# A change to a kernel

A Trainium2 kernel in raw Bass. Each change is traced through the code before it is run; then its result is given, and at the end why.

## The kernel

This version passes the check below. Parts that the changes do not touch are left out, as marked.

~~~python
from contextlib import ExitStack
import numpy as np
import concourse.bass as bass
from concourse import mybir
F32 = mybir.dt.float32
BF16 = mybir.dt.bfloat16
I32 = mybir.dt.int32
ALU = mybir.AluOpType
ACT = mybir.ActivationFunctionType
AX = mybir.AxisListType.X
P = 128
B, L, D = 4, 512, 256
N = B * L
T = N // P
TB = L // P
KD = D // P
H, HD = 16, 16
# ... lines 18 to 21 left out
BANK = 512
EPS = 1e-5
SCALE = HD ** -0.5
G = 4
GROUPS = B * H // G
# ... lines 27 to 29 left out
PROD = len(K_PARTS[0])
# ... lines 31 to 33 left out
HALF = HD * PROD
ONES_WORD = float(np.array([0x3F803F80], np.uint32).view(np.float32)[0])
ROW_TILE = P // 2
base = lambda h: ROW_TILE * (h % 2)
place = lambda h, half: half * (G // 2) + h // 2
# ... lines 39 to 46 left out
class Tail:
    def __init__(self, env, c, name, banks, tiles, kc, behind=0, inputs=True, copied=False, slots=None, scaled=False):
        self.env, self.tiles, self.kc, self.banks, self.behind = env, tiles, kc, banks, behind
# ... lines 50 to 53 left out
        sb, sem = env.alloc(c)
# ... lines 55 to 77 left out
        at = self.banks[which] * BANK + c % self.slots[which] * width
        return self.env.PS[:, at:at + width]
    def free(self, engine, sem, c, ring=None):
# ... lines 81 to 88 left out
    def turn(self, pe, ps, i, src):
# ... lines 90 to 179 left out
    def act_out(self, act, c):
        act.wait_ge(self.s_xT_ps, c + 1)
        ts = self.tiles(c)
        xT = self.env.xT[:, :, :].rearrange("p k (t n) -> p k t n", n=P)[:, :, ts[0]:ts[-1] + 1:ts[1] - ts[0], :]
# ... lines 184 to 188 left out
class LastChunk:
    HALVES = 2
    def __init__(self, env, tail, sem, c):
        self.env, self.tail, self.c = env, tail, c
# ... lines 193 to 207 left out
    def of(self, h):
        return slice(h * self.n, (h + 1) * self.n)
    def turned(self, h):
        at = (2 + h) * BANK
# ... lines 212 to 216 left out
    def turn(self, pe, h, i, src):
# ... lines 218 to 228 left out
    def act_in(self, act, h):
        act.wait_ge(self.s_cT_ps, h + 1)
        act.wait_ge(self.tail.s_proj, self.c)
        out, src = self.copy_in(h)
        act.activation(out, src, ACT.Copy).then_inc(self.s_cT[h], 1)
    def dve_in(self, dve, h):
        dve.wait_ge(self.s_cT_ps, h + 1)
        dve.wait_ge(self.tail.s_proj, self.c)
        out, src = self.copy_in(h)
        dve.tensor_copy(out, src).then_inc(self.s_cT[h], 1)
# ... lines 239 to 246 left out
    def dve_stats(self, dve, h):
# ... lines 248 to 250 left out
        dve.tensor_tensor(tail.r[:, 0, u, :], self.proj(h).rearrange("p (t n) -> p t n", t=self.n), self.x(h),
                          ALU.add).then_inc(self.s_r, 1)
# ... lines 253 to 260 left out
        dve.tensor_scalar(tail.ve[:, 0, u], tail.mv[:, 0, u, 1], EPS, None, ALU.add).then_inc(self.s_ve, 1)
# ... lines 262 to 278 left out
    def act_out(self, act, h):
        act.wait_ge(self.s_xT_ps, h + 1)
        ts = self.ts[h]
        xT = self.env.xT[:, :, :].rearrange("p k (t n) -> p k t n", n=P)[:, :, ts[0]:ts[-1] + 1:self.step, :]
        act.activation(xT, self.turned(h).rearrange("p (k t n) -> p k t n", k=KD, t=self.n), ACT.Copy).then_inc(self.s_xT, 1)
# ... lines 284 to 293 left out
class Split:
    def __init__(self, env, c, name, width, bias, dst, slots, ring, rope=None, width_of=None, homes=None):
        self.env, self.width, self.bias, self.dst, self.rope, self.ring = env, width, bias, dst, rope, ring
# ... lines 297 to 300 left out
        sb, sem = env.alloc(c)
# ... lines 302 to 316 left out
    def part(self, n, which):
# ... lines 318 to 320 left out
    def act_hi(self, act, n, ps):
# ... lines 322 to 324 left out
        if self.rope:
            act.wait_ge(self.s_whole, n + 1)
            act.activation(self.part(n, 0), self.whole[:, u, :], ACT.Copy).then_inc(self.s_hi, 1)
        else:
            act.wait_ge(self.s_full, n + 1)
            act.activation(self.part(n, 0), ps, ACT.Identity, bias=self.bias(n)).then_inc(self.s_hi, 1)
    def act_mid(self, act, n):
        act.wait_ge(self.s_rest, n + 1)
        act.activation(self.part(n, 1), self.rest[:, n % self.ring, 0:self.width_of(n)], ACT.Copy).then_inc(self.s_mid, 1)
    def dve_rot(self, dve, n, full, ps_a, ps_b):
# ... lines 335 to 340 left out
        dve.scalar_tensor_tensor(self.tb[:, u, :], ps_b, bb, self.rope(n)[1], ALU.add, ALU.mult).then_inc(self.s_rot, 1)
    def dve_rest(self, dve, n, ps=None):
# ... lines 343 to 349 left out
        else:
            dve.scalar_tensor_tensor(self.rest[:, u, 0:self.width_of(n)], ps, self.bias(n), self.part(n, 0),
                                     ALU.add, ALU.subtract).then_inc(self.s_rest, 1)
    def pool_whole(self, pool, n):
# ... lines 354 to 357 left out
        pool.tensor_tensor(self.whole[:, u, :], self.ta[:, n % 2, :], self.tb[:, n % 2, :], ALU.add).then_inc(self.s_whole, 1)
    def pool_lo(self, pool, n):
        u = n % self.ring
        pool.wait_ge(self.s_mid, n + 1)
        pool.tensor_tensor(self.part(n, 2), self.rest[:, u, 0:self.width_of(n)], self.part(n, 1), ALU.subtract).then_inc(self.s_lo, 1)
    def sp_out(self, sp, n):
        sp.wait_ge(self.s_lo, n + 1)
        for dst, parts in zip(self.dst(n), self.slots(n)):
            for s0, slots, j, same in slot_runs(parts):
                src = self.parts[:, n % self.ring, j:j + (1 if same else slots), 0:self.width_of(n)]
                if same:
                    src = src.to_broadcast([P, slots, self.width_of(n)])
                to = dst if len(parts) == 1 else dst[:, s0:s0 + slots, :]
                sp.dma_start(to, src).then_inc(self.s_out[n % self.ring], 16)
# ... lines 372 to 378 left out
        self.env = env
        sb, sem = env.alloc(c)
# ... lines 381 to 408 left out
        self.env = env
        sb, sem = env.alloc(c)
# ... lines 411 to 456 left out
        self.env, self.items, self.dst = env, items, dst
        sb, sem = env.alloc(c)
# ... lines 459 to 487 left out
        for i, kt in enumerate(kts):
# ... lines 489 to 493 left out
def l0_attn(nc, env):
# ... lines 495 to 502 left out
    Q_BANK = lambda c, s: (4 if c == 0 else 2) if c < 2 and s % 2 else 0
# ... lines 504 to 506 left out
    with ExitStack() as c_:
        sb, sem = env.alloc(c_)
# ... lines 509 to 513 left out
        half = sb("half", [P, 2, D], F32)
        sc = sb("sc", [P, B, B, H], F32)
        mx = sb("mx", [P, B, H], F32)
# ... lines 517 to 561 left out
        with nc.Block() as block:
# ... lines 563 to 583 left out
            def _(pe):
                def project(c, s):
# ... lines 586 to 595 left out
                    bank = lambda e: (Q_BANK(c, s) + e) * BANK
# ... lines 597 to 663 left out
                for c in range(TB):
                    ahead = c + 1 < TB
# ... lines 666 to 713 left out
            def _(act):
                for n, (dst, src) in enumerate(env.loads["a"]):
                    act.dma_start(dst, src).then_inc(s_wa if n >= 2 else s_w0, 16)
                for dst, src in env.loads["c"]:
                    act.dma_start(dst, src).then_inc(s_wc, 16)
# ... lines 719 to 741 left out
                for c in range(TB):
                    ahead = c + 1 < TB
# ... lines 744 to 779 left out
                act.activation(env.qk[:, 0:L], F_PS, ACT.Identity, bias=env.wf[:, KD * CD:KD * CD + 1]).then_inc(s_f, 1)
# ... lines 781 to 805 left out
            def _(dve):
# ... lines 807 to 811 left out
                def first_scores(v5):
                    made = 0
                    for s in range(B):
                        dve.wait_ge(s_qkv, s + 1)
                        for keys_of in range(2 if s else 1):
                            n = s if keys_of else s + 1
                            pr = prod[:, made % 2, 0:n, :].rearrange("p t (h d) -> p t h d", d=HD)
                            if keys_of:
                                q, k = v5[:, 0:n, :, 0:HD], v5[:, s, :, HD:2 * HD].unsqueeze(1).to_broadcast([P, n, H, HD])
                                to = sc[:, 0:n, s, :]
                            else:
                                q, k = v5[:, s, :, 0:HD].unsqueeze(1).to_broadcast([P, n, H, HD]), v5[:, 0:n, :, HD:2 * HD]
                                to = sc[:, s, 0:n, :]
                            made += 1
                            dve.tensor_tensor(pr, q, k, ALU.mult).then_inc(s_prod, 1)
# ... lines 827 to 829 left out
                def scores(c, v5):
                    dve.wait_ge(s_qkv, B * (c + 1))
                    for s in range(B):
                        pr = prod[:, s % 2, :, :].rearrange("p t (h d) -> p t h d", d=HD)
                        dve.tensor_tensor(pr, v5[:, s, :, 0:HD].unsqueeze(1).to_broadcast([P, B, H, HD]),
                                          v5[:, :, :, HD:2 * HD], ALU.mult).then_inc(s_prod, 1)
# ... lines 836 to 878 left out
                dve.scalar_tensor_tensor(bparts[:, :], brow[:, 1, :], env.ident[0:3, 2:3], brow[:, 0, :],
                                         ALU.mult, ALU.add).then_inc(s_bp, 1)
                for c in range(TB):
                    attend(c)
                def key_bias(n, t):
                    if n % 8 == 0:
                        dve.wait_ge(s_cx0, n)
                    dve.tensor_tensor_reduce(byc[:, n % 8, :], env.x[:, t, :], env.crow[:, 0:D], 1.0, 0.0,
                                             ALU.mult, ALU.add, cx0[:, t:t + 1]).then_inc(s_cx0, 1)
# ... lines 888 to 907 left out
def l0_xattn(nc, env):
# ... lines 909 to 913 left out
    env.logits = M_PS[:, P:P + T * E]
    with ExitStack() as c_:
        sb, sem = env.alloc(c_)
# ... lines 917 to 957 left out
        env.s_fw = sem("f_w")
        ROUNDS = ((0, 8), (8, CT))
        SPLIT = BANK // P
        bank = lambda n: PS[:, n * BANK:(n + 1) * BANK]
        with nc.Block() as block:
            @block.sync
            def _(sp):
# ... lines 965 to 971 left out
                for dst, src in env.loads["f"]:
                    sp.dma_start(dst, src).then_inc(env.s_fw, 16)
# ... lines 974 to 979 left out
            def _(pe):
# ... lines 981 to 996 left out
                def turn(t, n):
# ... lines 998 to 1011 left out
                def values(t):
                    b = t // TB
                    if t >= 1:
                        pe.wait_ge(s_z, t)
                    else:
                        pe.wait_ge(s_f, B - 1)
                    if t >= 3:
                        logits(t - 3)
                    if t % TB == 0:
                        pe.wait_ge(s_c[b], 32)
                    for n, (k0, k1) in enumerate(ROUNDS):
                        pe.wait_ge(s_pTa, 2 * t + n + 1)
                        for kt in range(k0, k1):
                            rows = ctx_rows(kt)
                            last = pe.matmul(M_PS[:, 0:P], ctx_sb[0:rows, b, kt, :], pT[0:rows, t % 2, kt, :],
                                             start=(kt == 0), stop=(kt == CT - 1))
                    last.then_inc(s_zps, 1)
# ... lines 1029 to 1113 left out
            def _(dve):
# ... lines 1115 to 1125 left out
                def shift(t):
                    dve.wait_ge(s_sps, t + 1)
                    dve.tensor_reduce(mxs[:, t:t + 1], S_PS[:, 0:CTX], AX, ALU.max).then_inc(s_mx, 1)
# ... lines 1129 to 1131 left out
                def norm(t):
# ... lines 1133 to 1137 left out
                    dve.scalar_tensor_tensor(r[:, t % 2, :], O_PS[:, 0:D], rinv[:, t:t + 1], env.x[:, t, :],
                                             ALU.mult, ALU.add).then_inc(s_r, 1)
# ... lines 1140 to 1142 left out
                    dve.tensor_scalar(ve[:, :], mv[:, 1:2], EPS, None, ALU.add).then_inc(s_ve, 1)
                    dve.wait_ge(s_rstd, t + 1)
                    dve.tensor_scalar(env.x[:, t, :], r[:, t % 2, :], mv[:, 0:1], rstd[:, 0:1],
                                      ALU.subtract, ALU.mult).then_inc(s_xn, 1)
# ... lines 1147 to 1155 left out
def l0_ffn(nc, env, hb):
    w, PS = env.w, env.PS
    R = 3
    with ExitStack() as c_:
        sb, sem = env.alloc(c_)
# ... lines 1161 to 1206 left out
        def shared_dve(dve, n):
            c, f = items[n]
            dve.wait_ge(s_sg, n + 1)
            dve.tensor_tensor(hT[:, f, c * L:(c + 1) * L], silu[:, n % 2, :],
                              PS[:, (shared_bank(n) + 1) * BANK:(shared_bank(n) + 2) * BANK],
                              ALU.mult).then_inc(s_sh, 1)
# ... lines 1213 to 1218 left out
        with ExitStack() as c2:
# ... lines 1220 to 1258 left out
            with nc.Block() as block:
                @block.sync
                def _(sp):
# ... lines 1262 to 1276 left out
                    for dst, src in env.loads["1"]:
                        sp.dma_start(dst, src).then_inc(s_l1, 16)
# ... lines 1279 to 1294 left out
                def _(pe):
                    def turn(j, u):
# ... lines 1297 to 1353 left out
                def _(act):
                    def turn(j, u):
# ... lines 1356 to 1394 left out
                def _(dve):
# ... lines 1396 to 1403 left out
                    dve.tensor_reduce(top[:, :], lg[:, :, :], AX, ALU.max).then_inc(s_top, 1)
# ... lines 1405 to 1441 left out
                    for n in range(2, ROUTE_ITEMS):
                        for t in range((n - 2) * TB, min((n - 1) * TB, T)):
                            dve.tensor_scalar(xs[:, t, :], env.x[:, t, :], sg[:, t:t + 1], None, ALU.mult).then_inc(s_xs, 1)
                        shared_dve(dve, n)
                    def hidden(j, u):
# ... lines 1447 to 1449 left out
                        dve.tensor_tensor(ht[:, u, :, :].rearrange("p f n -> p (f n)"), sgt[:, j % 2, :],
                                          GU(j)[:, F:2 * F], ALU.mult).then_inc(s_h, 1)
# ... lines 1452 to 1464 left out
                    for n, of in enumerate("sx"):
                        dve.tensor_copy(bvb(n), w[of + "_bv"].unsqueeze(2).to_broadcast([P, KD, P])).then_inc(s_bvb, 1)
# ... lines 1467 to 1471 left out
def combine_and_prepare(nc, env, hT, xs, slot, hb):
    w, PS = env.w, env.PS
    LAG, AHEAD = 4, 3
    LOADS = (6, 8, 10)
# ... lines 1476 to 1480 left out
    with ExitStack() as c_:
        _, sem = env.alloc(c_)
# ... lines 1483 to 1508 left out
        with nc.Block() as block:
# ... lines 1510 to 1574 left out
            def _(dve):
                val.init(dve)
                for c in range(STEPS):
                    if c < CHUNKS:
# ... lines 1579 to 1582 left out
                        dve.tensor_tensor(tail.r[:, u, :, :], tail.r[:, u, :, :], xs[:, 2 * c:2 * c + 2, :],
                                          ALU.add).then_inc(s_all, 1)
# ... lines 1585 to 1618 left out
class HeadBuffers:
    RING = 3
    def __init__(self, env, c, name, NK, causal, qp, kp, vp, Q=None):
        self.NK, self.causal, self.qp, self.kp, self.vp = NK, causal, qp, kp, vp
        self.LOADS = 4 + (4 if causal else 4 * PROD)
        self.ring = self.RING
        sb, _ = env.alloc(c)
        self.K = sb(name + "_K", [P, self.RING, G * NK], BF16)
        self.Q = Q if Q is not None else sb(name + "_Q", [P, self.RING, G, L], BF16)
        self.mx = sb(name + "_mx", [P, 2, G * TB], F32)
    def grow(self, env, c, name, ring):
        sb, sem = env.alloc(c)
        self.ring, more = ring, ring - self.RING
        self.K2 = sb(name + "_K2", [P, more, G, self.NK], BF16)
        self.Q2 = sb(name + "_Q2", [P, more, G, L], BF16)
        self.s_kq += [sem(f"{name}_kq{u}") for u in range(self.RING, ring)]
    def k(self, u):
        return self.K[:, u, :].rearrange("p (h n) -> p h n", h=G) if u < self.RING else self.K2[:, u - self.RING]
    def q(self, u):
        return self.Q[:, u] if u < self.RING else self.Q2[:, u - self.RING]
    def semaphores(self, sem, name):
        self.s_kq = [sem(f"{name}_kq{u}") for u in range(self.RING)]
    def ones(self, engine, u):
        for tile in range(2):
            end = (tile + 1) * ROW_TILE
            last = engine.memset(self.k(u)[end - 32:end, 0:G // 2, :].rearrange("p h n -> p (h n)"), 1.0)
        return last
    def ones_tile(self, engine, u, tile):
        end = (tile + 1) * ROW_TILE
        return engine.memset(self.K[end - 32:end, u, 0:G // 2 * self.NK].bitcast(F32), ONES_WORD)
    def load_q(self, sp, g, u):
        for half in range(2):
            for odd in range(2):
                at, to = base(odd), place(0, half)
                sp.dma_start(self.q(u)[at:at + HALF, to:to + G // 2, :], self.qp(g, half, odd)).then_inc(self.s_kq[u], 16)
    def load_k(self, sp, g, u):
        for half in range(2):
            for odd in range(2):
                at, to = base(odd), place(0, half)
                if self.causal:
                    sp.dma_start(self.k(u)[at:at + HALF, to:to + G // 2, :],
                                 self.kp(g, half, odd)).then_inc(self.s_kq[u], 16)
                else:
                    for j, part in enumerate(K_PARTS[half]):
                        sp.dma_start(self.k(u)[at + j:at + HALF:PROD, to:to + G // 2, :],
                                     self.kp(g, part, odd)).then_inc(self.s_kq[u], 16)
class LaterQueries:
    def __init__(self, env, tail, split):
        self.env, self.tail, self.split = env, tail, split
    def ps(self, n):
        return self.env.PS[:, n % 4 * BANK:(n % 4 + 1) * BANK]
    def project(self, pe, n, out, ks=range(KD)):
        env, (b, m) = self.env, divmod(n, KD)
        pe.wait_ge(self.tail.s_xT, TB // 2 * (b + 1))
        for k in ks:
            last = pe.matmul(out, env.w["x_wq"][:, k, m * P:(m + 1) * P], env.xT[:, k, b * L:(b + 1) * L],
                             start=(k == 0), stop=(k == KD - 1))
        if k == KD - 1:
            last.then_inc(self.split.s_full, 1)
# ... lines 1678 to 1689 stand in the diff
        found = [kind[h] for half in (heads[:2], heads[2:]) for kind in kinds for h in half if kind[h]]
        units.append(found[0].pop(0))
    return units
CAUSAL_UNITS = [(h + j, qt) for h in range(0, G, 2) for qt in (3, 0, 2, 1) for j in range(2)]
UNIT_BANKS = 3
class FirstMaxima:
    STEP = len(CAUSAL_UNITS) // 2
    BEFORE_REST = 6
    def __init__(self, env, hb, sem):
        self.env, self.hb = env, hb
        self.s_1 = sem("sa_1")
        self.s_1free = sem("sa_1free")
    def bank(self, n):
        return self.env.PS[:, n % UNIT_BANKS * BANK:(n % UNIT_BANKS + 1) * BANK]
    def pe_unit(self, pe, n):
        h, qt = CAUSAL_UNITS[n]
        if n == 0:
            pe.wait_ge(self.hb.s_kq[0], 16 * self.hb.LOADS)
        if n >= UNIT_BANKS:
            pe.wait_ge(self.s_1free, n - UNIT_BANKS + 1)
        tile, to, width = base(h), place(h, 0), (qt + 1) * P
        pe.matmul(self.bank(n)[:, 0:width], self.hb.q(0)[tile:tile + HALF, to, qt * P:(qt + 1) * P],
                  self.hb.k(0)[tile:tile + HALF, to, 0:width], start=True, stop=True,
                  tile_position=(tile, 0)).then_inc(self.s_1, 1)
    def dve_unit(self, dve, n):
        h, qt = CAUSAL_UNITS[n]
        dve.wait_ge(self.s_1, n + 1)
        src, col, width = self.bank(n), h % 2 * G * TB // 2 + h // 2 * TB, (qt + 1) * P
        dve.tensor_tensor_reduce(src[:, 0:width], src[:, 0:width], self.env.later[:, L - width:L], 1.0, -3e38,
                                 ALU.add, ALU.max, self.hb.mx[:, 0, col + qt:col + qt + 1]).then_inc(self.s_1free, 1)
def heads_loop(nc, env, name, hb, OT, keys=None, queries=None):
    PS = env.PS
    NK, causal = hb.NK, hb.causal
    R = 5 if causal else hb.RING
    KT = -(-NK // P)
    PAIRS = KT * G // 2
    rows = lambda kt: min(P, NK - kt * P)
    by = lambda g: mx[:, g % 2, :].rearrange("p (o c) -> p o c", o=2)
    q0 = lambda kt: kt * P if causal else 0
    cut = [0, NK] if causal else [0, BANK, 2 * BANK, NK - LEFT, NK]
    CUTS = len(cut) - 1
# ... lines 1731 to 1738 stand in the diff
    TURNS = 3
    POINTS = TURNS * KT
    BEHIND = 3 if causal else 4
    rest_after = {(1, BEHIND + 1 + 2 * i): n for i, n in enumerate(keys.rest)} if causal else {}
    LATER = range(2 * KD, B * KD)
    project_at = {3 + 2 * (KD * i + k): (n, k) for i, n in enumerate(LATER) for k in range(KD)}
    split_after = {10 + 4 * i: n for i, n in enumerate(LATER)}
    LAST_POINT = POINTS * (U - EARLY) // U + 2
    assert BEHIND < LEAD and EARLY >= LEAD
    def due(point, count):
        return min(count, count * (point + 1) // POINTS + 1)
    def at(g, n):
        return g * U + n + (max(g - 1, 0) + (n > BEHIND and g > 0))
    def shift_at(g):
# ... lines 1753 to 1760 stand in the diff
        sb, sem = env.alloc(c)
# ... lines 1762 to 1768 stand in the diff
        if R > hb.RING:
            hb.grow(env, c, name, R)
        if causal:
            s_tri = sem(name + "_tri")
        s_ones = sem(name + "_ones")
        s_v = [sem(f"{name}_v{u}") for u in range(R)]
        s_mq = [sem(f"{name}_mq{u}") for u in range(R)]
        s_1 = keys.first.s_1 if causal else sem(name + "_1")
        s_1free = keys.first.s_1free if causal else sem(name + "_1free")
        if not causal:
            s_cuts = sem(name + "_cuts")
# ... lines 1780 to 1782 left out
        s_mh = sem(name + "_mh")
# ... lines 1784 to 1788 left out
        bank = lambda place: PS[:, (4 + place % R1) * BANK:(5 + place % R1) * BANK]
        M_PS = lambda g: bank(shift_at(g))[0:2 * COLS, 0:P]
        O_PS = PS[:, 7 * BANK:8 * BANK]
        with nc.Block() as block:
            @block.sync
            def _(sp):
                def maxima(g, u):
                    if causal:
                        sp.wait_ge(s_1free, reduced(shift_at(g)))
                    else:
                        sp.wait_ge(s_mrow, g + 1)
                    for odd in range(2):
                        to = base(odd) + HALF
                        sp.dma_start(hb.q(u)[to:to + 2, 0:G // 2, :].rearrange("p h (t n) -> p (h t) n", n=P),
                                     mrow[odd * COLS:(odd + 1) * COLS, :]).then_inc(s_mq[u], 16)
# ... lines 1804 to 1807 left out
                if causal:
# ... lines 1809 to 1827 left out
                for g in range(GROUPS - 1):
                    if g >= 1 or not causal:
                        maxima(g + 1, (g + 1) % R)
                    if g + R < GROUPS:
                        reload(g, g % R)
            @block.gpsimd
            def _(pool):
                def load_v(g, u):
                    full = NK // P
                    if causal and g % G == 0:
# ... lines 1838 to 1842 left out
                def reload_v(g, u):
                    pool.wait_ge(s_pv, g * KT + (PR + KT))
                    load_v(g + R, u)
                def triangle(g, kt):
                    pool.wait_ge(s_exp, g * PAIRS + (kt + 1) * (G // 2))
                    square = Pr[:, kt, :, 0:P]
# ... lines 1849 to 1859 stand in the diff
                        pool.wait_ge(s_1, shift_at(g - 1) + 1)
                    pool.tensor_copy(mh[:, :, 0, :], by(g)).then_inc(s_step, 1)
# ... lines 1862 to 1867 stand in the diff
                    last.then_inc(s_xb, 1)
                    pool.wait_ge(s_xb, 1)
# ... lines 1870 to 1875 stand in the diff
                    keys.split.pool_lo(pool, n)
                pool.wait_ge(keys.split.s_lo, keys.rest[-1] + 1)
                for u in range(hb.RING, R):
                    hb.ones(pool, u).then_inc(s_ones, 1)
                pool.wait_ge(s_ones, R - hb.RING)
                for g in range(GROUPS):
                    for kt in range(KT):
                        triangle(g, kt)
                        if kt == 1 and 1 <= g <= GROUPS - R:
                            reload_v(g - 1, (g - 1) % R)
            @block.tensor
            def _(pe):
# ... lines 1888 to 1893 stand in the diff
                    if n == 0:
                        pe.wait_ge(hb.s_kq[u], 16 * hb.LOADS * (first + 1))
                    bank_free(at(g, n))
                    h, qt, e = units[n]
                    tile, to, out = base(h), place(h, 0), bank(at(g, n))
                    if qt is None:
                        for t in range(TB):
                            last = pe.matmul(out[:, t * LEFT:(t + 1) * LEFT],
# ... lines 1902 to 1907 stand in the diff
                                         hb.k(u)[tile:tile + HALF, to, cut[e]:cut[e] + width], start=True, stop=True,
                                         tile_position=(tile, 0))
                    last.then_inc(s_1, 1)
                def shift(g):
                    bank_free(shift_at(g))
                    pe.wait_ge(s_mh, g + 1)
                    pe.matmul(M_PS(g), mh[:, :, :, :].rearrange("p o e c -> p (o e c)"), env.identb,
                              start=True, stop=True).then_inc(s_1, 1)
                def scores(g, u, kt, h, first):
# ... lines 1917 to 1922 left out
                    w_ = L - q0(kt)
                    out = lambda j: S_PS(p)[0:r, j, 0:w_]
                    for half in range(2):
                        for j in range(2):
                            tile, to, depth = base(j), place(h, half), HALF + 2 * (half == 0)
                            last = pe.matmul(out(j), hb.k(u)[tile:tile + depth, to, kt * P:kt * P + r],
                                             hb.q(u)[tile:tile + depth, to, q0(kt):L], start=(half == 0),
                                             stop=(half == 1), tile_position=(tile, 0))
                    last.then_inc(s_2, 1)
                def values(g, u, kt, first):
                    r = rows(kt)
                    if kt == 0:
                        pe.wait_ge(s_v[u], 16 * VLOADS * (first + 1))
                        pe.wait_ge(s_ot, g + 1)
                    if causal:
                        pe.wait_ge(s_tri, g * KT + (kt + 1))
                    else:
                        pe.wait_ge(s_exp, g * PAIRS + (kt + 1) * (G // 2))
                    for h in range(G):
                        last = pe.matmul(O_PS[h * VW:(h + 1) * VW, q0(kt):L], Vg[0:r, u, kt, h * VW:(h + 1) * VW],
                                         Pr[0:r, (u * KT + kt) % PR, h, 0:L - q0(kt)], start=(kt == 0), stop=(kt == KT - 1),
# ... lines 1944 to 1953 stand in the diff
                            if turn == 0:
                                scores(g, u, kt, 0, first)
                            elif turn == 1:
                                scores(g, u, kt, 2, first)
                            elif kt >= 1:
# ... lines 1959 to 1968 stand in the diff
                                shift(g + 1)
                for n in range(U):
                    if not causal and n in project_at:
                        block_, k = project_at[n]
                        queries.project(pe, block_, queries.ps(block_), (k,))
                    if not causal:
                        unit(0, 0, n, 0)
                for n in range(LEAD):
                    unit(1, 1, n, 0)
                    if n == BEHIND:
                        shift(0)
                group(0, 0, 0, False, 2)
                for g in range(1, GROUPS):
                    group(g, g % R, g // R, True, min(2, GROUPS - 1 - g))
                values(GROUPS - 1, (GROUPS - 1) % R, KT - 1, None)
            @block.scalar
            def _(act):
# ... lines 1986 to 1992 stand in the diff
                        w_ = L - q0(kt)
                        for h in range(0, G, 2):
                            p = (kt * G + h) // 2
                            act.wait_ge(s_2, g * PAIRS + (p + 1))
                            act.activation(Pr[0:r, (u * KT + kt) % PR, h:h + 2, 0:w_], S_PS(p)[0:r, :, 0:w_], ACT.Exp,
# ... lines 1998 to 2003 stand in the diff
                    act.wait_ge(s_1, shift_at(g) + 1)
                    act.activation(mrow[:, :], M_PS(g), ACT.Copy).then_inc(s_mrow, 1)
                act.sem_inc(s_pv, PR)
                act.sem_inc(s_ot, 1)
                if causal:
                    act.activation(part[0:1, 0, 0, 0:1], env.mhalf[0:1, 0:1], ACT.Exp)
# ... lines 2010 to 2022 left out
                group(0, 0, False)
                for g in range(1, GROUPS):
                    group(g, g % R, True)
                output(GROUPS - 1)
            @block.vector
# ... lines 2028 to 2037 stand in the diff
                        k1 = (qt + 1) * P
                        dve.tensor_tensor_reduce(src[:, 0:k1], src[:, 0:k1], env.later[:, L - k1:L], 1.0, -3e38,
                                                 ALU.add, ALU.max, mx[:, g % 2, col + qt:col + qt + 1]).then_inc(s_1free, 1)
                    else:
                        dve.tensor_reduce(part[:, g % 2, col + qt, e:e + 1], src[:, 0:cut[e + 1] - cut[e]], AX, ALU.max).then_inc(s_1free, 1)
                def of_cuts(g):
# ... lines 2044 to 2050 stand in the diff
                def low(g):
                    dve.wait_ge(s_step, g + 1)
                    dve.scalar_tensor_tensor(mh[:, :, 1, :], by(g), -1.0, mh[:, :, 0, :], ALU.mult, ALU.subtract).then_inc(s_mh, 1)
# ... lines 2054 to 2059 stand in the diff
                            unit(g, n)
                        if causal and (g, n) in rest_after:
                            keys.split.dve_rest(dve, rest_after[g, n])
                        if not causal and not g and n in split_after:
                            queries.split.dve_rest(dve, split_after[n], queries.ps(split_after[n]))
                        if g and n == 0 and not causal:
                            of_cuts(g - 1)
                        if causal and g and n == BEHIND - 3:
                            high(g - 1)
                        if causal and g and n == BEHIND - 2:
                            low(g - 1)
                        if causal and g and n == BEHIND:
                            shift(g - 1)
                if causal:
                    high(GROUPS - 1)
                    low(GROUPS - 1)
                    shift(GROUPS - 1)
                else:
                    of_cuts(GROUPS - 1)
def heads_tail(nc, env, name, OT, here, later_, hb=None):
    w, PS = env.w, env.PS
    queries = hb is not None
    wo, bo = w[here + "_wo"], w[here + "_bo"]
    STEPS = CHUNKS + 3
    blocks_at = lambda c: range((c - 5) // 2 * KD, (c - 3) // 2 * KD) if queries and c in (5, 7) else ()
    with ExitStack() as c_:
        sb, sem = env.alloc(c_)
        tail = Tail(env, c_, name, (2, 4, 2), PAIR_TILES, KD, behind=3)
        if queries:
            sp_ = Split(env, c_, "xq", L, lambda n: w["x_bq"][:, n % KD:n % KD + 1],
# ... lines 2090 to 2100 left out
        with nc.Block() as block:
            @block.tensor
            def _(pe):
                def by_query(t):
                    b, i = divmod(t, TB)
# ... lines 2106 to 2153 left out
            def _(dve):
                def context(t):
# ... lines 2156 to 2161 left out
                    dve.tensor_tensor(cx[:, t % 4, :].rearrange("p (h d) -> p h d", d=HD), o[:, :, 0:HD],
                                      rc[:, t % 2, :].unsqueeze(2).to_broadcast([P, H, HD]), ALU.mult).then_inc(s_cx, 1)
# ... lines 2164 to 2174 left out
            if queries:
                @block.sync
                def _(sp):
# ... lines 2178 to 2181 left out
                    for dst, src in env.loads["d"]:
                        sp.dma_start(dst, src).then_inc(s_wd, 16)
# ... lines 2184 to 2192 left out
def l1_out(nc, env, OT, wo):
# ... lines 2194 to 2199 left out
    with ExitStack() as c_:
        sb, sem = env.alloc(c_)
# ... lines 2202 to 2223 left out
        at = lambda s, behind: s - behind if 0 <= s - behind < CHUNKS else None
        with nc.Block() as block:
# ... lines 2226 to 2310 left out
            def _(dve):
# ... lines 2312 to 2316 left out
                def context(t):
# ... lines 2318 to 2323 left out
                    dve.tensor_tensor(cx[:, t % 4, :].rearrange("p (h d) -> p h d", d=HD), o[:, :, 0:HD],
                                      rc[:, t % 2, :].unsqueeze(2).to_broadcast([P, H, HD]), ALU.mult).then_inc(s_cx, 1)
                def leaves(c):
# ... lines 2327 to 2329 left out
                    above = og[:, c % 2, :, 0, :]
                    for level in range(1, DEPTH):
# ... lines 2332 to 2336 left out
                        above = dst
# ... lines 2338 to 2342 left out
                for s in range(STEPS):
# ... lines 2344 to 2349 left out
                    if s == 1:
                        dve.wait_ge(s_wps, 2)
                        dve.tensor_tensor(lw[:, :, :], PS[:, 6 * BANK:7 * BANK].rearrange("p (k n) -> p k n", k=KD),
                                          w["d_bout"].unsqueeze(1).to_broadcast([P, KD, D]), ALU.add).then_inc(s_lw, 1)
# ... lines 2354 to 2381 left out
COLS = {"x_bk": "a", "c0_bq": "c", "c0_bk": "c", "s_bq": "1", "s_bk": "1", "x_bq": "1", "s_bv": "1", "x_bv": "1"}
def build(nc, d):
    env = Env()
    env.d = d
    with ExitStack() as ctx:
        layer_sems = []
        def alloc(c):
            def sb(name, shape, dt):
                return c.enter_context(nc.sbuf_tensor(name, shape, dt))
            def sem(name, keep=False):
                handle = nc.alloc_semaphore(name)
                if not keep:
                    layer_sems.append(handle)
                return handle
            return sb, sem
        def next_layer():
            with nc.Block() as block:
                @block.sync
                def _(sp):
                    numbers = sorted(handle.num for handle in layer_sems)
# ... lines 2402 to 2409 left out
        env.alloc, env.next_layer = alloc, next_layer
        sb, sem = alloc(ctx)
        scratch = lambda name, shape, dt: nc.dram_tensor(name, shape, dt, kind="Internal").ap()
        env.kw = scratch("kw", (B * D, CTX), F32)
        env.kx = scratch("kx", (B * D, 3, CTX), BF16)
        env.qx = scratch("qx", (2, B * H * HALF, L), BF16)
        env.vx = scratch("vx", (GROUPS, CTX, G * VW), F32)
        env.ks = scratch("ks", (B * D * len(SLOTS["k"]), L), BF16)
        env.qs = scratch("qs", (B * D * len(SLOTS["q"]), L), BF16)
        env.vs = scratch("vs", (GROUPS, L, G * VW), F32)
        env.xg = scratch("xg", (ETILES * P, D), F32)
        env.yg = scratch("yg", (ETILES * P, D), F32)
        env.xg_t = env.xg.rearrange("(j p) n -> j p n", p=P)
        env.yg_t = env.yg.rearrange("(j p) n -> j p n", p=P)
        env.gu_t, env.dn_t = d["f_gu"], d["f_dn"]
        psum = ctx.enter_context(nc.psum_tensor("psum", [P, 8 * BANK], F32))
        env.PS = psum[:, :]
        env.x = sb("x_sb", [P, T, D], F32)
        env.xT = sb("xT_sb", [P, KD, N], F32)
        env.cf = sb("cf_sb", [P, CF], F32)
        env.cb = sb("cb_sb", [P, P], BF16)
        mh = sb("mhalf", [P, TB], F32)
        env.mhalf = mh[:, :]
        at = 0
# ... lines 2434 to 2437 left out
        env.ident, env.tri, env.ones, env.iota16, env.thr16, env.iota32, env.cos, env.sin, env.sin_neg, env.later = parts
        env.identb = env.cb[:, :]
        env.w, env.loads = {}, {"a": [], "c": [], "f": [], "1": [], "d": []}
# ... lines 2441 to 2510 left out
    at = 0
# ... lines 2512 to 2515 left out
    put(np.eye(P, dtype=np.float32))
# ... lines 2517 to 2563 left out
~~~

## The check

Each version is built for the chip and then run in the instruction-level simulator with its race detector on. The run must end, and the outputs must be finite and agree with the reference within bounds. A version can fail by a data race, a semaphore race, a deadlock, NaN or inf, wrong values, a read of memory that it has not written, or a refusal by the build. The simulator fills memory that was never written with NaN and refuses most reads of bytes that still belong to an earlier tile.

## Change 1, to the kernel above

~~~diff
--- before.py
+++ after.py
@@ -1678,12 +1678,31 @@
     def stored(self, engine):
         self.split.sp_end(engine, B * KD)
 LEFT = 128
+LOWEST = -3e38
 def units_of_cuts(cuts):
     long = {h: [(h, qt, e) for qt in range(TB) for e in range(cuts - 2)] + [(h, None, cuts - 1)] for h in range(G)}
     short = {h: [(h, qt, cuts - 2) for qt in range(TB)] for h in range(G)}
     units = []
     for n in range(G * (TB * (cuts - 1) + 1)):
         four, turn = divmod(n, 4)
+        odd = (0, four % 2, (four + 1) % 2, 1)[turn]
+        heads = (odd, odd + 2, 1 - odd, 3 - odd)
+        kinds = (short, long) if turn == 1 else (long, short)
+        found = [kind[h] for half in (heads[:2], heads[2:]) for kind in kinds for h in half if kind[h]]
+        units.append(found[0].pop(0))
+    return units
+PAIRED = {3: (1, 0), 7: (3, 0), 9: (3, 1), 11: (3, 2)}
+def paired_units(cuts):
+    taken = [(h, qt, e) for h, qt in PAIRED.values() for e in range(2)]
+    long = {h: [u for u in [(h, qt, e) for qt in range(TB) for e in range(cuts - 2)] if u not in taken] + [(h, None, cuts - 1)]
+            for h in range(G)}
+    short = {h: [(h, qt, cuts - 2) for qt in range(TB)] for h in range(G)}
+    units = []
+    for n in range(G * (TB * (cuts - 1) + 1)):
+        four, turn = divmod(n, 4)
+        if four in PAIRED and turn % 2:
+            units.append(PAIRED[four] + (turn // 2,))
+            continue
         odd = (0, four % 2, (four + 1) % 2, 1)[turn]
         heads = (odd, odd + 2, 1 - odd, 3 - odd)
         kinds = (short, long) if turn == 1 else (long, short)
@@ -1731,8 +1750,11 @@
     if causal:
         units = [(h, qt, 0) for h, qt in CAUSAL_UNITS]
     else:
-        units = units_of_cuts(CUTS)
+        units = paired_units(CUTS)
     U = len(units)
+    ABOVE = () if causal else [4 * four + 1 for four in sorted(PAIRED)]
+    UNDER = () if causal else [n + 2 for n in ABOVE]
+    paired = lambda g, n, of: g >= 1 and n in of
     R1 = UNIT_BANKS
     EARLY = U if causal else 18
     LEAD = U if causal else 5
@@ -1753,8 +1775,16 @@
         return at(g + 1, BEHIND) + 1 if g < GROUPS - 1 else at(g, U - 1) + 1
     ROW_AT = 9
     by_scalar = {} if causal else {shift_at(g): g for g in range(GROUPS)}
+    pair_of = lambda g, n: (g - 1) * len(ABOVE) + (ABOVE if n in ABOVE else UNDER).index(n)
+    by_relu = {at(g, n): pair_of(g, n) for g in range(1, GROUPS) for n in ABOVE}
     def reduced(place):
-        return place + 1 - sum(at_ <= place for at_ in by_scalar)
+        return place + 1 - sum(at_ <= place for at_ in by_scalar) - sum(at_ <= place for at_ in by_relu)
+    def maxima_at(before, ahead):
+        after = [(1, n) for n in range(EARLY, U)] * (ahead >= 1) + [(2, n) for n in range(EARLY)] * (ahead >= 2)
+        if not before:
+            after = [(1, n) for n in range(LEAD, EARLY)] + after
+        ends = [min(len(after), due(point, U if before else len(after))) for point in range(POINTS)]
+        return [after[ends[point - 1] if point else 0:ends[point]] for point in range(POINTS)]
     COLS = G * TB
     VLOADS = 1 if NK % P == 0 else 2
     with ExitStack() as c:
@@ -1762,7 +1792,13 @@
         Vg = sb(name + "_V", [P, R, KT, G * VW], F32)
         PR = KT if causal else R
         Pr = sb(name + "_P", [P, PR, G, L], F32)
-        part = sb(name + "_part", [P, 2, COLS, CUTS], F32)
+        part = sb(name + "_part", [P, 2, COLS, CUTS if causal else CUTS + 1], F32)
+        if not causal:
+            Qn = env.xT[:, 0, 0:R * G // 2 * L // 2].bitcast(BF16).rearrange("p (u h n) -> p u h n", u=R, h=G // 2)
+            excess = env.xT[:, 1, 0:2 * BANK].rearrange("p (u n) -> p u n", u=2)
+            s_lowest = sem(name + "_lowest")
+            s_neg = sem(name + "_neg")
+            s_excess = sem(name + "_excess")
         mx = hb.mx
         mh = sb(name + "_mh", [P, 2, 2, COLS // 2], BF16)
         mrow = sb(name + "_mrow", [2 * COLS, P], BF16)
@@ -1849,11 +1885,20 @@
                     pool.affine_select(square, square, [[0, G], [1, P]], ALU.is_ge, 0.0, base=0,
                                        channel_multiplier=-1).then_inc(s_tri, 1)
                 if not causal:
+                    pool.memset(part[:, :, :, :].rearrange("p a c e -> p (a c e)"), LOWEST).then_inc(s_lowest, 1)
                     for n in LATER:
                         queries.split.pool_lo(pool, n)
                     queries.stored(pool)
                 for g in range(R):
                     load_v(g, g)
+                def negated(g):
+                    u = g % R
+                    if g >= 2:
+                        pool.wait_ge(s_mh, g - 1)
+                    pool.wait_ge(hb.s_kq[u], 16 * hb.LOADS * (g // R + 1))
+                    pool.tensor_scalar(Qn[ROW_TILE:ROW_TILE + HALF, u], hb.q(u)[ROW_TILE:ROW_TILE + HALF, 0:G // 2, :], -1.0, None,
+                                       ALU.mult).then_inc(s_neg, 1)
+                    pool.wait_ge(s_neg, g)
                 def parts(g):
                     pool.wait_ge(s_cuts, g + 1)
                     if g:
@@ -1862,6 +1907,7 @@
                     pool.wait_ge(s_step, g + 1)
                     pool.tensor_tensor(mh[:, :, 1, :], by(g), mh[:, :, 0, :], ALU.subtract).then_inc(s_mh, 1)
                 if not causal:
+                    negated(1)
                     parts(0)
                     for t in range(T):
                         last = pool.tensor_tensor(env.x[:, t, :], env.x[:, t, :], env.w["x_bo"], ALU.add)
@@ -1870,6 +1916,8 @@
                     for g in range(1, GROUPS):
                         if 2 <= g <= GROUPS - R + 1:
                             reload_v(g - 2, (g - 2) % R)
+                        if g + 1 < GROUPS:
+                            negated(g + 1)
                         parts(g)
                     return
                 for n in keys.rest:
@@ -1888,6 +1936,8 @@
                 def bank_free(place):
                     if place >= R1 and place - R1 in by_scalar:
                         pe.wait_ge(s_mrow, by_scalar[place - R1] + 1)
+                    elif place >= R1 and place - R1 in by_relu:
+                        pe.wait_ge(s_excess, by_relu[place - R1] + 1)
                     elif place >= R1:
                         pe.wait_ge(s_1free, reduced(place - R1))
                 def unit(g, u, n, first):
@@ -1902,6 +1952,13 @@
                                              hb.q(u)[tile:tile + HALF, to, t * P:(t + 1) * P],
                                              hb.k(u)[tile:tile + HALF, to, cut[e]:NK], start=True, stop=True,
                                              tile_position=(tile, 0))
+                    elif paired(g, n, ABOVE):
+                        pe.wait_ge(s_neg, g)
+                        pe.matmul(out[:, 0:BANK], hb.q(u)[tile:tile + HALF, to, qt * P:(qt + 1) * P],
+                                  hb.k(u)[tile:tile + HALF, to, 0:BANK], start=True, stop=False, tile_position=(tile, 0))
+                        last = pe.matmul(out[:, 0:BANK], Qn[tile:tile + HALF, u, to, qt * P:(qt + 1) * P],
+                                         hb.k(u)[tile:tile + HALF, to, BANK:2 * BANK], start=False, stop=True,
+                                         tile_position=(tile, 0))
                     else:
                         width = (qt + 1) * P if causal else cut[e + 1] - cut[e]
                         last = pe.matmul(out[:, 0:width], hb.q(u)[tile:tile + HALF, to, qt * P:(qt + 1) * P],
@@ -1944,10 +2001,7 @@
                                          tile_position=(0, h * VW))
                     last.then_inc(s_pv, 1)
                 def group(g, u, first, before, ahead):
-                    after = [(1, n) for n in range(EARLY, U)] * (ahead >= 1) + [(2, n) for n in range(EARLY)] * (ahead >= 2)
-                    if not before:
-                        after = [(1, n) for n in range(LEAD, EARLY)] + after
-                    done = 0
+                    here = maxima_at(before, ahead)
                     for kt in range(KT):
                         for turn in range(TURNS):
                             point = kt * TURNS + turn
@@ -1959,10 +2013,8 @@
                                 values(g, u, kt - 1, first)
                             elif before:
                                 values(g - 1, (u + R - 1) % R, KT - 1, None)
-                            while done < min(len(after), due(point, U if before else len(after))):
-                                a, m = after[done]
+                            for a, m in here[point]:
                                 unit(g + a, (u + a) % R, m, first + (u + a) // R)
-                                done += 1
                                 if (a, m) == (2, BEHIND):
                                     shift(g + 1)
                             if ahead == 1 and point == LAST_POINT:
@@ -1986,7 +2038,15 @@
                 def output(g):
                     act.wait_ge(s_pv, g * KT + (PR + KT))
                     act.activation(OT[:, g:g + 1, :].rearrange("p g n -> p (g n)"), O_PS, ACT.Copy).then_inc(s_ot, 1)
+                def above(g, n):
+                    i = pair_of(g, n)
+                    act.wait_ge(s_1, at(g, n) + 1)
+                    if i >= 2:
+                        g_, n_ = (i - 2) // len(UNDER) + 1, UNDER[(i - 2) % len(UNDER)]
+                        act.wait_ge(s_1free, reduced(at(g_, n_)))
+                    act.activation(excess[:, i % 2, :], bank(at(g, n)), ACT.Relu).then_inc(s_excess, 1)
                 def group(g, u, before):
+                    here = maxima_at(before, min(2, GROUPS - 1 - g))
                     for kt in range(KT):
                         act.wait_ge(s_pv, g * KT + (kt + 1))
                         r = rows(kt)
@@ -1998,6 +2058,9 @@
                                            scale=SCALE).then_inc(s_exp, 1)
                         if kt == 0 and before:
                             output(g - 1)
+                        for a, n in [unit for turn in range(TURNS) for unit in here[kt * TURNS + turn]]:
+                            if paired(g + a, n, ABOVE):
+                                above(g + a, n)
                         if not causal and kt == ROW_AT and g + 1 < GROUPS:
                             row(g + 1)
                 def row(g):
@@ -2028,10 +2091,19 @@
             def _(dve):
                 def unit(g, n):
                     h, qt, e = units[n]
+                    if paired(g, n, ABOVE):
+                        return
                     dve.wait_ge(s_1, at(g, n) + 1)
                     src = bank(at(g, n))
                     col = h % 2 * COLS // 2 + h // 2 * TB
-                    if qt is None:
+                    if paired(g, n, UNDER):
+                        i = pair_of(g, n)
+                        dve.wait_ge(s_excess, i + 1)
+                        dve.tensor_tensor_reduce(src, src, excess[:, i % 2, :], 1.0, LOWEST, ALU.add, ALU.max,
+                                                 part[:, g % 2, col + qt, e:e + 1]).then_inc(s_1free, 1)
+                    elif not causal and not g and n in ABOVE:
+                        dve.tensor_reduce(part[:, 0, col + qt, CUTS:CUTS + 1], src, AX, ALU.max).then_inc(s_1free, 1)
+                    elif qt is None:
                         dve.tensor_reduce(part[:, g % 2, col:col + TB, e], src[:, 0:TB * LEFT].rearrange("p (t k) -> p t k", t=TB),
                                           AX, ALU.max).then_inc(s_1free, 1)
                     elif causal:
@@ -2044,7 +2116,8 @@
                     dve.wait_ge(s_1free, reduced(at(g, U - 1)))
                     if g >= 2:
                         dve.wait_ge(s_mh, g - 1)
-                    dve.tensor_reduce(mx[:, g % 2, :], part[:, g % 2, :, :], AX, ALU.max, negate=True).then_inc(s_cuts, 1)
+                    columns = CUTS if g else CUTS + 1
+                    dve.tensor_reduce(mx[:, g % 2, :], part[:, g % 2, :, 0:columns], AX, ALU.max, negate=True).then_inc(s_cuts, 1)
                 def high(g):
                     dve.wait_ge(s_1free, reduced(at(g, U - 1)))
                     dve.tensor_scalar(mh[:, :, 0, :], by(g), -1.0, None, ALU.mult).then_inc(s_step, 1)
@@ -2054,6 +2127,8 @@
                 def shift(g):
                     dve.wait_ge(s_1, shift_at(g) + 1)
                     dve.tensor_copy(mrow[:, :], M_PS(g)).then_inc(s_1free, 1)
+                if not causal:
+                    dve.wait_ge(s_lowest, 1)
                 for g in range(GROUPS):
                     for n in range(U):
                         if g or not causal:
~~~

### Trace

1. Hunks in order.
- `LOWEST`, `PAIRED`, `paired_units`: a new unit list for the cross-attention maxima.
- `ABOVE`, `UNDER`, `paired`: unit index sets.
- `pair_of`, `by_relu`, `reduced`, `maxima_at`: bank-release counts and the placing of units.
- `part` gains a column. `Qn` and `excess` are laid over `env.xT`. New semaphores are `s_lowest`, `s_neg`, `s_excess`.
- Pool: a memset of `part`, `negated`, and its calls.
- PE: `bank_free`, the two-matmul unit, the `here` loop.
- ACT: `above` and its calls.
- DVE: skip ABOVE, add at UNDER, column CUTS in group 0, `of_cuts` width, wait on `s_lowest`.

2. Unit list. Non-causal `CUTS` = 4, so U = 4·(4·3+1) = 52. ABOVE = [13, 29, 37, 45] and UNDER = [15, 31, 39, 47]. Unit 13 is (1,0,0) and 15 is (1,0,1); 45 is (3,2,0) and 47 is (3,2,1). Can `found[0]` be empty? Remaining long units are 9+7+9+3 = 28, short ones 16, total 44; the list has 52−8 = 44 other places. Each is filled once, none twice.

3. Arithmetic. ABOVE writes q·k0 with `start=True`, then adds (−q)·k1 with `start=False` over the same 512 columns. The zero region is that one bank, cleared by the first, so the second accumulates. ACT takes relu(a−b); at UNDER the bank holds b, and `ALU.add` then `ALU.max` gives the row maximum of max(a,b). Negating bf16 is exact. Does `Qn` hold the right rows? Paired heads are 1 and 3, base 64; `negated` fills rows 64 to 64+HALF, and `to` = h//2 is 0 or 1, inside its two places. Operand rows match the row tile (64,0).

4. Overlay on `env.xT`. R = 3, so `Qn` takes floats 0 to 1535 of plane 0, 512 per slot; `excess` takes floats 0 to 1023 of plane 1. `project` for LATER (n = 4..7, b = 2,3) reads floats 1024 to 2047 of both planes. Slot 2 of `Qn` therefore lies on bytes that b = 2, k = 0 reads. Is `negated(2)` later? Pool first runs `pool_lo` for every LATER block; each waits `s_mid`, which follows `s_rest`, which follows the projection's `s_full`. Then `parts(0)` waits `s_cuts` too. So the overlap is ordered. `negated(1)` writes floats 512 to 1023 and `excess` stays below 1024; blocks 0..3 were projected in `heads_tail` (`blocks_at`), an earlier Block. Later layers' use of `xT` is partly left out; nothing printed reads the old contents after this loop.

5. Reuse of `Qn` and reads of `q(u)`. `negated(g+1)` overwrites the slot of group g−2. Pool has by then passed `parts(g-1)`, i.e. `s_cuts` ≥ g, so DVE has consumed group g−1's last unit and PE, whose matmuls complete in order, has finished group g−2's. Can SP reload `q(u)` while Pool reads it? PE waits `s_neg` ≥ g before unit 13 of group g, ahead of that group's scores, and the reload must follow those scores (its exact wait is left out). The `maxima` DMA writes rows base+HALF onward, disjoint. `pool.wait_ge(s_neg, g)` sees g increments, one per call.

6. `part`. Is slot e = 0 of the paired columns ever stale? In group 0 an ABOVE maximum goes to column 4, not 0, so column 0 there keeps −3e38. Group 0 reduces columns 0:5, with column 4 either LOWEST or real; later groups reduce 0:4. DVE waits `s_lowest` before its first write. All read bytes are written.

7. Counts. `reduced` subtracts ABOVE places only for g ≥ 1, the same ones where DVE returns without an increment. Group 0 still increments at 13, 29, 37, 45. `bank_free` for place+3 waits `s_excess` ≥ i+1, exactly the ACT read of that bank. First trip: (1,13) is i = 0, wait 1. Middle: (2,13) is i = 4. Last: (15,45) is i = 14·4+3 = 59, wait 60. Each bank has one reader engine between PE writes, so no bank is shared by two engines at once.

8. `excess` ring. ACT at i ≥ 2 waits `s_1free` for UNDER of i−2: i = 2 (unit 37) waits unit 15 of group 1; i = 4 waits unit 39 of group 1. That reader is an earlier PE place. DVE reads after `s_excess` ≥ i+1. Closed both ways.

9. Deadlock between PE and ACT. ACT runs `above` after both exps of kt. Could PE reach place+3 before `scores(kt,2)`? The value of NK is not printed. The cuts need 1152 < NK ≤ 1664; on a guess of KT = 12, POINTS would be 36. Group 0 has 65 units, at most 2 per point; others 52/36 on that guess. ABOVE at kt.0 can be followed by n+1 there, and n+3 comes at kt.1 after the second scores. ACT then needs `s_pv` from values(kt−3) and, at i ≥ 2, the `s_1free` of step 8. No cycle.

10. `output(g-1)` at kt = 0 waits for values issued at point 2. Units in kt 0 are 18 to 22, with no ABOVE. So that passes.

11. `row(g+1)` at kt = 9 comes after kt 9's `above` calls. Would an ABOVE past the shift sit there? For g from 1 to 13 the shift follows the 39th entry of the list, on that guess at point 26; (2,13) is the 48th, reached when 52(p+1)//36+1 = 48, p = 32, kt 10. In group 0, on the same guess, (2,4) is the 52nd at point 28 and (2,13) the 61st at point 33, kt 11. Both follow the row. With KT = 10 this would cycle, since (2,13) would fall at point 27; the unprinted NK leaves this residue.

12. Pool chain. `negated(g+1)` waits `s_kq` from reload(g−2), which follows scores of g−2 and `maxima(g-1)`, which needs `parts(g-1)`, already issued. PE's (g+1,13) is issued late in group g−1, after values(g−2) finished at point 2, so `reload_v` and `negated` can both finish. `parts(1)` follows `negated(2)`, whose load is an initial one. No circle.

13. Legality. Pool touches SBUF only. DVE's reduce has one PSUM and one SBUF input, fp32 out to PSUM. ACT reads PSUM and writes fp32 SBUF. Growth is 128 bytes per partition; three semaphores are added, their total unseen.

14. Causal path: ABOVE is empty, `by_relu` empty, `maxima_at` yields the old sequence, and columns of `part` stay CUTS.

15. Weighing: no fault was found. The riskiest access is Pool's write of `Qn` slot 2 over `xT` columns still projected, closed by the `pool_lo` loop over LATER standing before it. The remaining doubt is NK in step 11 and the unseen reload waits. A pass is forecast.

Verdict before the run: it passes the check (chance of passing: 83 in 100).

### Result

The version passed the check. It also gave the right result on a Trainium2 chip.

## Why change 1 passed

A near version failed with a data race:

~~~text
RaceCondition: Serialization hazard (Pool instruction with Q7 core 0 reading SBUF partitions 64-79 then Pool instruction with Q7 core 4 reading SBUF partitions 64-79): the earlier instruction is Pool instruction #323 and engine Pool is only synchronized with Pool instructions through #316 when the current instruction issues; two Q7 cores both reading, or both writing, the same 16 SBUF partitions at the same time can corrupt data and hang the Pool engine (seen on trn2 hardware). Make the Pool engine wait for the earlier instruction's completion before it issues the current one.
Earlier instruction:
[cut]
~~~

From that version to this one:

~~~diff
--- before.py
+++ after.py
@@ -1894,7 +1894,10 @@
                 def negated(g):
                     u = g % R
+                    if g >= 2:
+                        pool.wait_ge(s_mh, g - 1)
                     pool.wait_ge(hb.s_kq[u], 16 * hb.LOADS * (g // R + 1))
                     pool.tensor_scalar(Qn[ROW_TILE:ROW_TILE + HALF, u], hb.q(u)[ROW_TILE:ROW_TILE + HALF, 0:G // 2, :], -1.0, None,
                                        ALU.mult).then_inc(s_neg, 1)
+                    pool.wait_ge(s_neg, g)
                 def parts(g):
                     pool.wait_ge(s_cuts, g + 1)
~~~

`negated` starts its Pool operands at partition 64 (`ROW_TILE`), while the instructions around it start at partition 0. The Q7 cores are counted from an operand's start partition, as the message shows: core 0 of `negated` reads partitions 64-79, and core 4 of a start-0 instruction reads the same ones. Pool issue order does not hold the second back until the first completes. The GPSIMD page says this, and the message states the hazard for two cores both reading.

`pool.wait_ge(s_neg, g)` makes Pool wait for `negated(g)` itself: one increment per call, g running 1, 2, and so on. The near version lacked it. Its message has core 0 first and core 4 second, so Pool instruction #323 is a `negated`. The later one is likely `pool.tensor_copy(mh[:, :, 0, :], by(g))` in `parts`; the message as cut does not name it.

The added leading wait covers the opposite order. Before `negated(g + 1)` it asks `s_mh` for g, which the subtraction in `parts(g - 1)` supplies. Between `parts(0)` and `negated(2)` the additions to `env.x` are closed by `pool.wait_ge(s_xb, 1)`. A version lacking only one of the two waits was not run. Before `negated(1)`, `queries.stored(pool)` stands after the `pool_lo` calls; its waits are left out.

The trace in hindsight. The forecast was right. The trace nevertheless missed the sharpest risk. Step 5 quoted `pool.wait_ge(s_neg, g)` only to count its increments, and step 12 treated the leading wait's neighbourhood only as a possible circle. Neither asked which Q7 cores serve partitions 64-79 before and after `negated`. Steps 2 to 8 soundly close the unit list, the `env.xT` overlay, the `part` columns and the `excess` ring. Steps 9 to 11 rested on a guessed KT = 12, and step 5 on the left-out wait in `reload`. The pass settles that no cycle or race appears there in the simulator; it does not print NK.

To carry over. When a change adds a Pool compute instruction whose operand starts at a partition other than its neighbours', count the Q7 cores from each start, and look for a completion wait both before and after it.
